# A change to a kernel

A Trainium2 kernel in Tile for eight cores. Each change is traced through the code before it is run; then its result is given, and at the end why.

## The inputs

From the reference program:

~~~python
kernel_name = 'mk_macaron_d1_jaxref_r8_098fc4'
~~~

The reference program's inputs, by name, type and shape, before any split over the cores:

~~~text
L0_attn_x: bfloat16 [1, 2048, 128]
L0_attn_W_qkv: bfloat16 [384, 128]
L0_attn_b_qkv: bfloat16 [384]
L0_ffn_group_centroids: bfloat16 [8, 128]
L0_ffn_expert_centroids: bfloat16 [32, 128]
L0_ffn_bias: bfloat16 [32]
L0_ffn_wg: bfloat16 [32, 128, 256]
L0_ffn_wu: bfloat16 [32, 128, 256]
L0_ffn_wd: bfloat16 [32, 256, 128]
L0_ffn_sg: bfloat16 [128, 256]
L0_ffn_su: bfloat16 [128, 256]
L0_ffn_sd: bfloat16 [256, 128]
~~~

## The kernel

This version passes the check below. Parts that the changes do not touch are left out, as marked.

~~~python
import numpy as np
import concourse.bass as bass
import concourse.tile as tile
from concourse import mybir
F32 = mybir.dt.float32
BF = mybir.dt.bfloat16
ALU = mybir.AluOpType
ACT = mybir.ActivationFunctionType
AX = mybir.AxisListType
ET = mybir.EngineType
GROUPS = [list(range(8))]
T, D, E, H = 2048, 128, 32, 256
NP = E // 2
CAP = 320.0
GATE0 = 4
def input_shard_spec():
    return {}
def _tables():
    inv = (1.0 / 10000.0 ** (np.arange(0, 8, 2, dtype=np.float32) / np.float32(8))).astype(np.float32)
    ang = np.arange(T, dtype=np.float32)[:, None] * inv[None, :]
    cos = np.cos(ang).astype(np.float32)
    sin = np.sin(ang).astype(np.float32)
    p = np.arange(128)
    i = p % 8
    cosT = cos[:, i % 4].T
    sinT = sin[:, i % 4].T * np.where(i < 4, -1.0, 1.0)[:, None]
    pc = np.zeros((8, 128, 528), np.float32)
    for c in range(8):
        for t in range(2):
            lo = t * 1024 + c * 128
            pc[c, :, t * 256:t * 256 + 128] = cosT[:, lo:lo + 128]
            pc[c, :, t * 256 + 128:t * 256 + 256] = sinT[:, lo:lo + 128]
        pc[c, :, 512:520] = (np.arange(8) < c)[None, :]
        pc[c, :, 520:528] = pc[c, :, 512:520] / 128
    sh = np.zeros((128, 128 * 3 + 16 + 4), np.float32)
    sh[:, 0:128] = np.eye(128)
    sh[:, 128:256] = (p[:, None] <= p[None, :])
    sh[p ^ 4, 256 + p] = 1.0
    sh[:, 384:400] = (p[:, None] // 8 == np.arange(16)[None, :])
    sh[:, 400:404] = ((p[:, None] // 8) % 4 == np.arange(4)[None, :])
    return pc, sh
def kernel(tc, ins, outs):
# ... lines 43 to 49 left out
    with tc.sbuf_pool(name="const", bufs=1) as cp, \
         tc.sbuf_pool(name="work", bufs=2) as wp, \
         tc.tile_pool(name="dram", bufs=1, space=bass.MemoryType.DRAM) as dram, \
         tc.psum_pool(name="ps", bufs=1) as pp:
        uid = [0]
        def ps(tag, bufs, nm, shape=(128, 512), dt=F32):
            uid[0] += 1
            return pp.tile(list(shape), dt, tag=tag, bufs=bufs, name="%s_%d" % (nm, uid[0]))
        def psM(nm, **kw):
            return ps("M", 2, nm, **kw)
        def wt(shape, dt, nm, bufs=2):
            uid[0] += 1
            return wp.tile(list(shape), dt, name="%s_%d" % (nm, uid[0]), tag=nm, bufs=bufs)
        xb = cp.tile([128, 2, D], BF, name="xb")
        sh = cp.tile([128, 404], F32, name="sh")
        nc.sync.dma_start(out=sh[:], in_=sh_dram[:, :])
        nc.scalar.dma_start(out=xb[:].unsqueeze(2), in_=x_in[0].rearrange("(t c p) d -> p t c d", t=2, p=128)[:, :, bass.ds(pid, 1), :])
        cent = cp.tile([40, D], BF, name="cent")
        nc.sync.dma_start(out=cent[0:8, :], in_=ins["L0_ffn_group_centroids"][:, :])
        nc.sync.dma_start(out=cent[8:40, :], in_=ins["L0_ffn_expert_centroids"][:, :])
        pc = cp.tile([128, 528], F32, name="pc")
        nc.scalar.dma_start(out=pc[:], in_=pc_dram[bass.ds(pid, 1), :, :].rearrange("o p f -> p (o f)"))
        wg = cp.tile([128, E, H], BF, name="wg")
        wu = cp.tile([128, E, H], BF, name="wu")
        wd = cp.tile([128, E, 2, D], BF, name="wd")
        sg = cp.tile([128, H], BF, name="sg")
        su = cp.tile([128, H], BF, name="su")
        sd = cp.tile([128, 2, D], BF, name="sd")
        bias_bc = cp.tile([128, E], BF, name="bias_bc")
        wqn = cp.tile([128, 3, D], BF, name="wqn")
        bcol = cp.tile([128, 2], BF, name="bcol")
        vb = cp.tile([128, D], BF, name="vb")
        flight = []
        def load(m, lo, hi):
# ... lines 84 to 91 left out
            if 6 < len(flight) < 18:
                tc.add_manual_dep(i.ins, flight[-5].ins.name, mybir.DependencyInfo(mybir.DependencyClass.Sync, mybir.DependencyReason.DATA),
# ... lines 94 to 117 left out
        with tc.manual_schedule(engines={ET.PE, ET.Activation, ET.DVE, ET.Pool}):
            junk = cp.tile([128, 2], F32, name="junk")
            nc.vector.memset(junk[:], 0.0)
            nc.scalar.activation(out=junk[:, 0:1], in_=junk[:, 1:2], func=ACT.Silu)
            ones_b = cp.tile([128, 128], BF, name="ones_b")
            nc.vector.memset(ones_b[:], 1.0)
            nhalf = cp.tile([128, 4], F32, name="nhalf")
            nc.vector.memset(nhalf[:], -0.5)
            zz = cp.tile([128, 128], BF, name="zz")
            nc.vector.memset(zz[:], 0.0)
            n128 = cp.tile([128, 1], BF, name="n128")
            nc.vector.memset(n128[:], 1.0 / 128)
            id32 = sh[:, 0:128]
            shb = cp.tile([128, 384], BF, name="shb")
# ... lines 132 to 135 left out
            priorb = cp.tile([128, 8], BF, name="priorb")
            prior = pc[:, 512:520]
            cT = cp.tile([128, 40], F32, name="cT")
            def centroids():
                c32 = cp.tile([40, D], F32, name="c32")
                csq = cp.tile([40, D], F32, name="csq")
                css = cp.tile([40, 1], F32, name="css")
                crn = cp.tile([40, 1], F32, name="crn")
                nc.vector.tensor_copy(out=c32[:], in_=cent[:])
                nc.vector.tensor_tensor(out=csq[:], in0=c32[:], in1=c32[:], op=ALU.mult)
                nc.vector.tensor_reduce(out=css[:], in_=csq[:], axis=AX.X, op=ALU.add)
                nc.vector.tensor_scalar(out=css[:], in0=css[:], scalar1=1e-24, scalar2=None, op0=ALU.max)
                yield
                nc.gpsimd.tensor_tensor(out=crn[:], in0=css[:], in1=nhalf[0:40, 0:1], op=ALU.pow)
                yield
                nc.vector.tensor_scalar(out=c32[:], in0=c32[:], scalar1=crn[:, 0:1], scalar2=None, op0=ALU.mult)
                pt = psM("pcT")
                nc.tensor.transpose(out=pt[:, 0:40], in_=c32[:], identity=sh[0:40, 0:40])
                nc.vector.tensor_copy(out=cT[:], in_=pt[:, 0:40])
                yield
            class S:
                pass
            st = {(f, t): S() for f in range(2) for t in range(2)}
            for k in st:
                st[k].xT = st[k].gated = st[k].opened = False
                st[k].left = NP + 1
                st[k].hs = []
                st[k].gbat = st[k].acc = None
                st[k].done = False
            st[(0, 0)].x, st[(0, 1)].x = xb[:, 0, :], xb[:, 1, :]
            cnts, states = [], []
            clock = [0, 0]
            def hold_pool(n):
                clock[1] = max(clock[1], clock[0] + n)
            def lnorm(x, norm, dt):
                s6 = wt([128, 6], F32, "s6")
                mv = wt([128, 2], F32, "mv")
                lt = wt([128, 2], F32, "lt")
                lr = wt([128, 2], F32, "lr")
                nc.vector.bn_stats(out=s6[:], in_=x)
                nc.vector.bn_aggr(out=mv[:], in_=s6[:])
                nc.vector.tensor_scalar(out=lt[:, 0:1], in0=mv[:, 1:2], scalar1=1e-5, scalar2=None, op0=ALU.add)
                nc.gpsimd.tensor_tensor(out=lr[:, 0:1], in0=lt[:, 0:1], in1=nhalf[:, 0:1], op=ALU.pow)
                if norm:
                    rc = wt([128, 1], F32, "rc")
                    nc.vector.reciprocal(out=rc[:], in_=lt[:, 0:1])
                    nc.vector.scalar_tensor_tensor(out=rc[:], in0=mv[:, 1:2], scalar=float(D), in1=rc[:], op0=ALU.mult, op1=ALU.mult)
                    nc.vector.tensor_scalar(out=lt[:, 1:2], in0=rc[:], scalar1=1e-24, scalar2=None, op0=ALU.max)
                yield 3
                xl = wt([128, D], dt, "xl%d" % norm)
                nc.vector.tensor_scalar(out=xl[:], in0=x, scalar1=mv[:, 0:1], scalar2=lr[:, 0:1], op0=ALU.subtract, op1=ALU.mult)
                if norm:
                    nc.gpsimd.tensor_tensor(out=lr[:, 1:2], in0=lt[:, 1:2], in1=nhalf[:, 0:1], op=ALU.pow)
                yield 2
                return xl, lr
            def router(f, t):
                s = st[(f, t)]
                xl, lr = yield from lnorm(s.x, 1, F32)
                pxt = psM("pxt")
                nc.tensor.transpose(out=pxt[:, 0:128], in_=xl[:], identity=id32)
                s.xTb = wt([128, 128], BF, "xTb")[:]
                xT32 = wt([128, 128], F32, "xT32")
                nc.vector.tensor_copy(out=s.xTb, in_=pxt[:, 0:128])
                nc.scalar.copy(out=xT32[:], in_=pxt[:, 0:128])
                s.xT = True
                yield 2
                prt = psM("prt")
                nc.tensor.matmul(prt[:, 0:40], lhsT=xT32[:], rhs=cT[:], start=True, stop=True)
                v8 = wt([128, 8], F32, "v8")
                gm = wt([128, 8], F32, "gm")
                es = wt([128, E], F32, "es")
                m8 = wt([128, 8], F32, "m8")
                sel = wt([128, E], BF, "sel", 3)
                nc.vector.max(out=v8[:], in_=prt[:, 0:8])
                nc.vector.scalar_tensor_tensor(out=es[:], in0=prt[:, 8:40], scalar=lr[:, 1:2], in1=bias_bc[:], op0=ALU.mult, op1=ALU.add)
                nc.vector.tensor_scalar(out=gm[:], in0=prt[:, 0:8], scalar1=v8[:, 3:4], scalar2=-1e9, op0=ALU.is_lt, op1=ALU.mult)
                nc.vector.tensor_tensor(out=es[:].rearrange("p (g k) -> p g k", k=4), in0=es[:].rearrange("p (g k) -> p g k", k=4),
                                        in1=gm[:].unsqueeze(2).broadcast_to([128, 8, 4]), op=ALU.add)
                nc.vector.max(out=m8[:], in_=es[:])
                nc.vector.tensor_scalar(out=sel[:], in0=es[:], scalar1=m8[:, 3:4], scalar2=None, op0=ALU.is_ge)
                nb = wt([128, 1], F32, "nb")
                nc.vector.tensor_scalar(out=nb[:], in0=m8[:, 0:1], scalar1=-0.5, scalar2=None, op0=ALU.mult)
                yield 2
                pcn = psM("pcn")
                nc.tensor.matmul(pcn[:, 0:E], lhsT=ones_b[:], rhs=sel[:], start=True, stop=True)
                cnt = wt([128, E], BF, "cnt")
                nc.vector.tensor_copy(out=cnt[:], in_=pcn[:, 0:E])
                hold_pool(10)
                th = wt([128, E], F32, "th")
                nc.scalar.activation(out=th[:], in_=es[:], func=ACT.Tanh, scale=0.5, bias=nb[:, 0:1])
                every = wt([128, 8, E], BF, "every", 3)
                with tc.collective(replica_groups=GROUPS, shared_outs=[every[:]], sems=1) as cc:
                    (recv,) = cc.sems
                    cc.remote_dma_broadcast_einops(every[:], cnt[:], remote_sem=recv, repeat="R p f -> S p R f")
                    cc.wait_inc(recv, 16, acquire=[every[:]])
                yield 2
                den = wt([128, E], F32, "den")
                ex = wt([128, E], F32, "ex")
                z = wt([128, 1], F32, "z")
# ... lines 235 to 238 left out
                nc.vector.tensor_reduce(out=z[:], in_=ex[:], axis=AX.X, op=ALU.add)
                nc.vector.reciprocal(out=z[:], in_=z[:])
                nc.vector.tensor_scalar(out=ex[:], in0=ex[:], scalar1=z[:, 0:1], scalar2=None, op0=ALU.mult)
                yield 4
                pos = psM("pos")
                terms = [(priorb[:, r:r + 1], every[:, r, :]) for r in range(8)]
                if t == 1:
                    terms += [(n128[:], cnts[f][:, r, :]) for r in range(8)]
                else:
                    cnts.append(every)
                nc.tensor.matmul(pos[:, 0:E], lhsT=caus, rhs=sel[:], start=True, stop=False, skip_group_check=True)
                for n, (w, ev) in enumerate(terms):
                    nc.tensor.matmul(pos[:, 0:E], lhsT=w.broadcast_to([128, 128]), rhs=ev, start=False, stop=(n == len(terms) - 1), skip_group_check=True)
                s.gate = wt([128, E], F32, "gate")[:]
                s.gateb = wt([128, E], BF, "gateb")[:]
                nc.vector.scalar_tensor_tensor(out=s.gateb, in0=pos[:, 0:E], scalar=CAP, in1=ex[:], op0=ALU.is_le, op1=ALU.mult)
                nc.vector.scalar_tensor_tensor(out=s.gate, in0=pos[:, 0:E], scalar=CAP, in1=ex[:], op0=ALU.is_le, op1=ALU.mult)
                yield 2
                s.gated = True
                spread(s, 0, 14)
                yield 1
            def router0(cents):
                x = xb
                s6 = wt([128, 2, 6], F32, "s6j")
                mv = wt([128, 2, 2], F32, "mvj")
# ... lines 264 to 277 left out
                xl = wt([128, 2, D], F32, "xlj")
                pxt = psM("pxt")
                for i in range(2):
                    nc.vector.tensor_scalar(out=xl[:, i, :], in0=x[:, i, :], scalar1=mv[:, i, 0:1], scalar2=lr[:, i:i + 1], op0=ALU.subtract, op1=ALU.mult)
                    nc.tensor.transpose(out=pxt[:, i * 128:(i + 1) * 128], in_=xl[:, i, :], identity=id32)
                xTb = wt([128, 256], BF, "xTbj")
                xT32 = wt([128, 256], F32, "xT32j")
                nc.scalar.copy(out=xT32[:], in_=pxt[:, 0:256])
                nc.vector.tensor_copy(out=xTb[:], in_=pxt[:, 0:256])
                next(cents)
                for i in range(2):
                    st[(0, i)].xTb = xTb[:, i * 128:(i + 1) * 128]
                    st[(0, i)].xT = True
                prt = psM("prt")
                for i in range(2):
                    nc.tensor.matmul(prt[:, i * 40:(i + 1) * 40], lhsT=xT32[:, i * 128:(i + 1) * 128], rhs=cT[:], start=True, stop=True)
# ... lines 294 to 339 left out
                nc.vector.reciprocal(out=z[:], in_=z[:])
                nc.vector.tensor_tensor(out=ex[:], in0=ex[:], in1=z[:].unsqueeze(2).broadcast_to([128, 2, E]), op=ALU.mult)
                yield GATE0
                pos = psM("pos")
                for i in range(2):
                    pi = pos[:, i * E:(i + 1) * E]
                    terms = [(priorb[:, r:r + 1].broadcast_to([128, 128]), every[:, r, i, :]) for r in range(8)]
                    if i == 1:
                        terms += [(n128[:].broadcast_to([128, 128]), every[:, r, 0, :]) for r in range(8)]
                    nc.tensor.matmul(pi, lhsT=caus, rhs=sel[:, i, :], start=True, stop=False, skip_group_check=True)
                    for n, (w, ev) in enumerate(terms):
                        nc.tensor.matmul(pi, lhsT=w, rhs=ev, start=False, stop=(n == len(terms) - 1), skip_group_check=True)
                gate = wt([128, 2, E], F32, "gatej")
                gateb = wt([128, 2, E], BF, "gatebj")
                posv = pos[:, 0:64].rearrange("p (i e) -> p i e", i=2)
                nc.vector.scalar_tensor_tensor(out=gateb[:], in0=posv, scalar=CAP, in1=ex[:], op0=ALU.is_le, op1=ALU.mult)
                nc.vector.scalar_tensor_tensor(out=gate[:], in0=posv, scalar=CAP, in1=ex[:], op0=ALU.is_le, op1=ALU.mult)
                yield 1
                for i in range(2):
                    st[(0, i)].gate, st[(0, i)].gateb = gate[:, i, :], gateb[:, i, :]
                    st[(0, i)].gated = True
                yield 1
                spread(st[(0, 1)], 16, 26)
            def spread(s, lo, after):
                pgt = psM("pgt", shape=(128, 1024), dt=BF)
                nc.tensor.transpose(out=pgt[0:E, 0:128], in_=s.gateb, identity=idb)
                gT = wt([E, 128], BF, "gT")
                nc.vector.tensor_copy(out=gT[:], in_=pgt[0:E, 0:128])
                uid[0] += 1
                gdr = dram.tile([E, 128], BF, name="gdr%d" % uid[0])
                nc.sync.dma_start(out=gdr[:], in_=gT[:])
                s.gb = wt([128, E, 128], BF, "gb")
                for c in range(lo, E, 8):
                    nc.sync.dma_start(out=s.gb[:, c:c + 8, :], in_=gdr[c:c + 8, :].unsqueeze(0).broadcast_to([128, 8, 128]))
                s.gblo = lo
                s.gbat = clock[0] + after
            WT = cp.tile([128, 5, D], BF, name="WT")
            Bc = cp.tile([128, 2, 2, 128], F32, name="Bc")
            def prep():
                nc.vector.tensor_copy(out=priorb[:], in_=pc[:, 520:528])
                yield 5
                bc32 = cp.tile([128, 4], F32, name="bc32")
                pw = psM("pw")
                nc.tensor.matmul(pw[:, 0:2], lhsT=perm, rhs=bcol[:], start=True, stop=True)
                nc.vector.tensor_copy(out=bc32[:, 2:4], in_=pw[:, 0:2])
                nc.vector.tensor_copy(out=bc32[:, 0:2], in_=bcol[:])
                yield 16
                pw = psM("pw")
                for j in range(2):
                    nc.tensor.matmul(pw[:, j * 128:(j + 1) * 128], lhsT=wqn[:, j, :], rhs=idb, start=True, stop=True)
                    nc.tensor.matmul(pw[:, (2 + j) * 128:(3 + j) * 128], lhsT=wqn[:, j, :], rhs=perm, start=True, stop=True)
                nc.scalar.copy(out=WT[:, 0:4, :], in_=pw[:].rearrange("p (j d) -> p j d", j=4))
                yield 2
                pw = psM("pw")
                nc.tensor.matmul(pw[:, 0:128], lhsT=wqn[:, 2, :], rhs=idb, start=True, stop=True)
                nc.scalar.copy(out=WT[:, 4, :], in_=pw[:, 0:128])
                yield 1
                for t in range(2):
                    cs, sn = pc[:, t * 256:t * 256 + 128], pc[:, t * 256 + 128:t * 256 + 256]
                    for j in range(2):
                        tmp = wt([128, 128], F32, "btmp")
                        nc.gpsimd.tensor_tensor(out=Bc[:, t, j, :], in0=cs, in1=bc32[:, j:j + 1].broadcast_to([128, 128]), op=ALU.mult)
                        nc.gpsimd.tensor_tensor(out=tmp[:], in0=sn, in1=bc32[:, 2 + j:3 + j].broadcast_to([128, 128]), op=ALU.mult)
                        nc.gpsimd.tensor_tensor(out=Bc[:, t, j, :], in0=Bc[:, t, j, :], in1=tmp[:], op=ALU.add)
                        yield 2
            def attention(t):
                x1 = st[(0, t)].y
                xa, _ = yield from lnorm(x1[:], 0, BF)
                pxa = psM("pxa", shape=(128, 1024), dt=BF)
                nc.tensor.transpose(out=pxa[:, 0:128], in_=xa[:], identity=idb)
                xaT = wt([128, 128], BF, "xaT")
                nc.vector.tensor_copy(out=xaT[:], in_=pxa[:, 0:128])
                yield 2
                pq = psM("pq")
                for j in (1, 3, 0, 2):
                    nc.tensor.matmul(pq[:, j * 128:(j + 1) * 128], lhsT=WT[:, j, :], rhs=xaT[:], start=True, stop=True)
                pv = psM("pv")
                nc.tensor.matmul(pv[:, 0:128], lhsT=xaT[:], rhs=WT[:, 4, :], start=True, stop=True)
                cs = pc[:, t * 256:t * 256 + 128].unsqueeze(1).broadcast_to([128, 2, 128])
                sn = pc[:, t * 256 + 128:t * 256 + 256].unsqueeze(1).broadcast_to([128, 2, 128])
                t1 = wt([128, 2, 128], F32, "t1")
                t2 = wt([128, 2, 128], F32, "t2")
                qk = wt([128, 2, 128], BF, "qk")
                v = wt([128, D], BF, "v")
                nc.vector.tensor_tensor(out=t1[:], in0=pq[:, 0:256].rearrange("p (j t) -> p j t", j=2), in1=cs, op=ALU.mult)
                nc.gpsimd.tensor_tensor(out=t1[:], in0=t1[:], in1=Bc[:, t, :, :], op=ALU.add)
                nc.vector.tensor_tensor(out=t2[:], in0=pq[:, 256:512].rearrange("p (j t) -> p j t", j=2), in1=sn, op=ALU.mult)
                nc.vector.tensor_tensor(out=v[:], in0=pv[:, 0:128], in1=vb[:], op=ALU.add)
                yield 1
                nc.vector.tensor_tensor(out=qk[:, 1, :], in0=t1[:, 1, :], in1=t2[:, 1, :], op=ALU.add)
                nc.vector.tensor_tensor(out=qk[:, 0, :], in0=t1[:, 0, :], in1=t2[:, 0, :], op=ALU.add)
                yield 1
                pk = psM("pk", shape=(128, 1024), dt=BF)
                nc.tensor.transpose(out=pk[:, 0:128], in_=qk[:, 1, :], identity=idb)
                ktm = wt([128, D], BF, "ktm")
                nc.scalar.copy(out=ktm[:], in_=pk[:, 0:128])
                kTm = wt([128, 4, 128], BF, "kTm")
                for j in range(4):
                    nc.scalar.activation(out=kTm[:, j, :], in_=qk[:, 1, :], func=ACT.Copy, scale=qm[:, j:j + 1])
                yield 1
                pS = psM("pS")
                nc.tensor.matmul(pS[:, 0:128], lhsT=ktm[:], rhs=v[:], start=True, stop=True)
                hold_pool(10)
                Sm = wt([128, 16, 8], F32, "Sm")
                Sc = wt([128, 8], F32, "Sc")
                nc.vector.tensor_tensor(out=Sm[:], in0=pS[:, 0:128].rearrange("p (h k) -> p h k", k=8), in1=hmb, op=ALU.mult)
                nc.vector.tensor_reduce(out=Sc[:], in_=Sm[:].rearrange("p h k -> p k h"), axis=AX.X, op=ALU.add)
                Sev = wt([128, 8, 8], F32, "Sev")
                with tc.collective(replica_groups=GROUPS, shared_outs=[Sev[:]], sems=1) as cc:
                    (recv,) = cc.sems
                    cc.remote_dma_broadcast_einops(Sev[:], Sc[:], remote_sem=recv, repeat="R p f -> S p R f")
                    cc.wait_inc(recv, 16, acquire=[Sev[:]])
                yield 1
                sc = wt([128, 4, 4, 128], BF, "sc", 1)
                caus4 = caus.unsqueeze(1).broadcast_to([128, 4, 128])
                for qd in range(4):
                    psc = psM("psc")
                    rows = slice(qd * 32, qd * 32 + 32)
                    for j in range(4):
                        nc.tensor.matmul(psc[:, j * 128:(j + 1) * 128], lhsT=kTm[rows, j, :], rhs=qk[rows, 0, :], start=True, stop=True)
                    pv4 = psc[:].rearrange("p (j t) -> p j t", j=4)
                    if qd % 2 == 1:
                        scu = wt([128, 4, 128], BF, "scu")
                        nc.scalar.copy(out=scu[:], in_=pv4)
                        nc.gpsimd.affine_select(out=sc[:, qd, :, :], in_=scu[:], pattern=[[0, 4], [1, 128]], base=0, channel_multiplier=-1,
                                                compare_op=ALU.is_ge, fill=0.0)
                    else:
                        nc.vector.tensor_tensor(out=sc[:, qd, :, :], in0=pv4, in1=caus4, op=ALU.mult)
                    yield 1
                po = ps("Y", 2, "po")
                nc.tensor.matmul(po[:, 0:128], lhsT=zz[:, 0:128], rhs=zz[:, 0:128], start=True, stop=False, skip_group_check=True)
                for h in range(16):
                    nc.tensor.matmul(po[:, h * 8:h * 8 + 8], lhsT=sc[:, h // 4, h % 4, :], rhs=v[:, h * 8:h * 8 + 8],
                                     start=False, stop=False, skip_group_check=True)
                Spm = wt([128, 8, 8], F32, "Spm")
                Spr = wt([128, 8], F32, "Spr")
                nc.vector.tensor_tensor(out=Spm[:], in0=Sev[:], in1=prior.unsqueeze(2).broadcast_to([128, 8, 8]), op=ALU.mult)
                if t == 1:
                    nc.vector.tensor_tensor(out=Spm[:], in0=Spm[:], in1=states[0][:], op=ALU.add)
                else:
                    states.append(Sev)
                nc.vector.tensor_reduce(out=Spr[:], in_=Spm[:].rearrange("p r k -> p k r"), axis=AX.X, op=ALU.add)
                Spx = wt([128, 16, 8], BF, "Spx")
                nc.vector.tensor_tensor(out=Spx[:], in0=hmb, in1=Spr[:].unsqueeze(1).broadcast_to([128, 16, 8]), op=ALU.mult)
                yield 1
                nc.tensor.matmul(po[:, 0:128], lhsT=qk[:, 0, :], rhs=Spx[:].rearrange("p h k -> p (h k)"), start=False, stop=True, skip_group_check=True)
                x2 = wt([128, D], F32, "x2")
                nc.vector.tensor_tensor(out=x2[:], in0=po[:, 0:128], in1=x1[:], op=ALU.add)
                st[(1, t)].x = x2[:]
                hold_pool(6)
                yield 1
            def finish(f, t):
                s = st[(f, t)]
                s.y = wt([128, D], F32 if f == 0 else BF, "y%d" % f)
                base = s.x
                if s.acc is not None:
                    tf = wt([128, D], F32, "tf")
                    nc.vector.scalar_tensor_tensor(out=tf[:], in0=s.acc[:], scalar=0.5, in1=s.x, op0=ALU.mult, op1=ALU.add)
                    base = tf[:]
                nc.vector.scalar_tensor_tensor(out=s.y[:], in0=s.py[:, 0:128], scalar=0.5, in1=base, op0=ALU.mult, op1=ALU.add)
            def half(t):
                while not st[(0, t)].done:
                    yield 1
                finish(0, t)
                yield 1
                yield from attention(t)
                yield from router(1, t)
                while not st[(1, t)].done:
                    yield 1
                finish(1, t)
                oall = cp.tile([128, 8, D], BF, name="oall%d" % t)
                with tc.collective(replica_groups=GROUPS, shared_outs=[oall[:]], sems=1) as cc:
                    (recv,) = cc.sems
                    cc.remote_dma_broadcast_einops(oall[:], st[(1, t)].y[:], remote_sem=recv, repeat="R p f -> S p R f")
                    cc.wait_inc(recv, 16, acquire=[oall[:]])
                nc.sync.dma_start(out=out[0, t * 1024:(t + 1) * 1024, :].rearrange("(r p) d -> p r d", p=128), in_=oall[:])
            chains = []
            def tick():
                clock[0] += 1
                assert clock[0] < 2000
                for c in list(chains):
                    c[1] -= 1
                    if c[1] <= 0:
                        try:
                            c[1] = next(c[0])
                        except StopIteration:
                            chains.remove(c)
            class U:
                def __init__(self, f, t, p):
                    self.f, self.t, self.p = f, t, p
                    self.s = st[(f, t)]
                    self.n = 1 if p < 0 else 2
                    self.kind = None
                    self.pe = False
            nmode = [0]
            def emit_gb(u):
                pb = psM("pb")
                for k in range(2):
                    e = 2 * u.p + k
                    nc.tensor.matmul(pb[:, k * 128:(k + 1) * 128], lhsT=u.s.gateb[:, e:e + 1].broadcast_to([128, 128]), rhs=idb, start=True, stop=True)
                gb = wt([128, 2, 128], BF, "gbp", 4)
                nc.scalar.copy(out=gb[:], in_=pb[:, 0:256].rearrange("p (k t) -> p k t", k=2))
                u.gb = gb[:]
            def emit_xg(u):
                u.xg = wt([128, 2, 128], BF, "xg", 4)
                eng = nc.vector if clock[0] < clock[1] else nc.gpsimd
                eng.tensor_tensor(out=u.xg[:], in0=u.gb, in1=u.s.xTb.unsqueeze(1).broadcast_to([128, 2, 128]), op=ALU.mult)
            def wslice(w, ws, u, k, j):
                return ws[:, j::2] if u.p < 0 else w[:, 2 * u.p + k, j::2]
            def emit_g(u):
                pg = ps("G", 2, "pg")
                for k in range(u.n):
                    for j in range(2):
                        nc.tensor.matmul(pg[:, (k * 2 + j) * 128:(k * 2 + j + 1) * 128], lhsT=wslice(wg, sg, u, k, j), rhs=u.s.xTb, start=True, stop=True)
                u.sl = wt([128, 512], BF, "sl", 4)
                nc.scalar.activation(out=u.sl[:, 0:u.n * 256], in_=pg[:, 0:u.n * 256], func=ACT.Silu)
            def emit_u(u):
                pu = ps("B", 2, "pu")
                for k in range(u.n):
                    for j in range(2):
                        nc.tensor.matmul(pu[:, (k * 2 + j) * 128:(k * 2 + j + 1) * 128], lhsT=wslice(wu, su, u, k, j),
                                         rhs=u.xg[:, k, :] if u.kind == "E" else u.s.xTb, start=True, stop=True)
                u.h = wt([128, 2, 2, 128], BF, "h" + u.kind, NP + 2 if u.kind == "D" else 4)
                w = u.n * 256
                hv = u.h[:].rearrange("p k j t -> p (k j t)")[:, 0:w]
                nmode[0] += 1
                if nmode[0] % (3 if u.kind == "E" else 4) == 1:
                    ub = wt([128, 512], BF, "ub")
                    nc.scalar.copy(out=ub[:, 0:w], in_=pu[:, 0:w])
                    nc.vector.tensor_tensor(out=hv, in0=ub[:, 0:w], in1=u.sl[:, 0:w], op=ALU.mult)
                else:
                    nc.vector.tensor_tensor(out=hv, in0=pu[:, 0:w], in1=u.sl[:, 0:w], op=ALU.mult)
            def closed(s):
                s.left -= 1
                if s.left == 2:
                    hold_pool(8)
                if s.left == 0:
                    s.done = True
            def emit_d(u):
                s = u.s
                if u.kind == "D":
                    s.hs.append(u)
                    return
                if not s.opened:
                    s.py = ps("Y", 2, "py")
                for k in range(u.n):
                    for j in range(2):
                        nc.tensor.matmul(s.py[:, 0:128], lhsT=u.h[:, k, j, :], rhs=sd[:, j, :] if u.p < 0 else wd[:, 2 * u.p + k, j, :],
                                         start=(not s.opened), stop=(s.left == 1 and k == u.n - 1 and j == 1), skip_group_check=True)
                        s.opened = True
                closed(s)
            def emit_dD(u):
                s = u.s
                pd = psM("pd")
                for k in range(2):
                    for j in range(2):
                        nc.tensor.matmul(pd[:, k * 128:(k + 1) * 128], lhsT=u.h[:, k, j, :], rhs=wd[:, 2 * u.p + k, j, :], start=(j == 0), stop=(j == 1))
                ndd[0] += 1
                u.yb = None
                if ndd[0] % 3 != 0:
                    u.yb = wt([128, 2, 128], BF, "yb", 4)
                    for k in range(2):
                        e = 2 * u.p + k
# ... lines 603 to 612 left out
            def emit_acc(u):
                s = u.s
                if u.yb is not None:
                    for k in range(2):
                        nc.tensor.matmul(s.py[:, 0:128], lhsT=idb, rhs=u.yb[:, k, :], start=False, stop=(s.left == 1 and k == 1), skip_group_check=True)
                closed(s)
            ndd = [0]
            accq = []
            def drain(limit):
                while accq:
                    emit_acc(accq.pop(0))
                for k in sorted(st):
                    s = st[k]
                    while s.gated and s.hs and limit > 0:
                        accq.append(s.hs.pop(0))
                        emit_dD(accq[-1])
                        limit -= 1
                if limit > 9:
                    drain_end()
            def drain_end():
                while accq:
                    emit_acc(accq.pop(0))
# ... lines 635 to 637 left out
            def ready(u):
                while not u.s.xT:
                    tick()
            def decide(u):
                if u.kind is None:
                    s = u.s
                    if u.p < 0:
                        u.kind = "S"
                    elif not s.gated:
                        u.kind = "D"
                    else:
                        u.kind = "E"
                        if s.gbat is not None and clock[0] >= s.gbat and 2 * u.p >= s.gblo:
                            u.gb = s.gb[:, 2 * u.p:2 * u.p + 2, :]
                        else:
                            emit_gb(u)
                            u.pe = True
            N = len(order)
            cents = centroids()
            next(cents)
            r0 = router0(cents)
            next(r0)
            for u in order[0:2]:
                decide(u)
                emit_g(u)
            next(r0)
            chains += [[r0, 1], [half(0), 0], [half(1), 0], [prep(), 0]]
            for n, u in enumerate(order):
                for m in range(n, min(N, n + 4)):
                    if order[m].s.xT:
                        decide(order[m])
                    else:
                        break
                for m in range(n, min(N, n + 3)):
                    if order[m].kind == "E" and not hasattr(order[m], "xg"):
                        emit_xg(order[m])
                if not hasattr(u, "sl"):
                    ready(u)
                    decide(u)
                    emit_g(u)
                if n + 1 < N and order[n + 1].s.xT and not hasattr(order[n + 1], "sl"):
                    decide(order[n + 1])
                    emit_g(order[n + 1])
                tick()
                emit_u(u)
                tick()
                if n >= 2:
                    emit_d(order[n - 2])
                drain(1)
            for u in order[-2:]:
                tick()
                emit_d(u)
            drain(99)
            while chains:
                tick()
~~~

## The check

Each version is built for the chip and then run in the instruction-level simulator with its race detector on. The run must end, and the outputs must be finite and agree with the reference within bounds. A version can fail by a data race, a semaphore race, a deadlock, NaN or inf, wrong values, a read of memory that it has not written, or a refusal by the build. The simulator fills memory that was never written with NaN and refuses most reads of bytes that still belong to an earlier tile. Tile gives a tile its slot at its first write; tiles of one tag take their slots in the order in which the code first writes them, while other ready work may be reordered; a deadlock over slots is found when the kernel is built.

## Change 1, to the kernel above

~~~diff
--- before.py
+++ after.py
@@ -12,7 +12,7 @@
 T, D, E, H = 2048, 128, 32, 256
 NP = E // 2
 CAP = 320.0
-GATE0 = 4
+GATE0 = 5
 def input_shard_spec():
     return {}
 def _tables():
@@ -164,6 +164,13 @@
                 st[k].done = False
             st[(0, 0)].x, st[(0, 1)].x = xb[:, 0, :], xb[:, 1, :]
             cnts, states = [], []
+            held = [0]
+            def lock():
+                while held[0]:
+                    yield 1
+                held[0] = 1
+            def unlock():
+                held[0] = 0
             clock = [0, 0]
             def hold_pool(n):
                 clock[1] = max(clock[1], clock[0] + n)
@@ -181,26 +188,31 @@
                     nc.vector.reciprocal(out=rc[:], in_=lt[:, 0:1])
                     nc.vector.scalar_tensor_tensor(out=rc[:], in0=mv[:, 1:2], scalar=float(D), in1=rc[:], op0=ALU.mult, op1=ALU.mult)
                     nc.vector.tensor_scalar(out=lt[:, 1:2], in0=rc[:], scalar1=1e-24, scalar2=None, op0=ALU.max)
-                yield 3
+                yield 4
                 xl = wt([128, D], dt, "xl%d" % norm)
                 nc.vector.tensor_scalar(out=xl[:], in0=x, scalar1=mv[:, 0:1], scalar2=lr[:, 0:1], op0=ALU.subtract, op1=ALU.mult)
                 if norm:
                     nc.gpsimd.tensor_tensor(out=lr[:, 1:2], in0=lt[:, 1:2], in1=nhalf[:, 0:1], op=ALU.pow)
-                yield 2
+                yield 3
                 return xl, lr
             def router(f, t):
                 s = st[(f, t)]
                 xl, lr = yield from lnorm(s.x, 1, F32)
+                yield from lock()
                 pxt = psM("pxt")
                 nc.tensor.transpose(out=pxt[:, 0:128], in_=xl[:], identity=id32)
+                yield 2
                 s.xTb = wt([128, 128], BF, "xTb")[:]
                 xT32 = wt([128, 128], F32, "xT32")
                 nc.vector.tensor_copy(out=s.xTb, in_=pxt[:, 0:128])
                 nc.scalar.copy(out=xT32[:], in_=pxt[:, 0:128])
+                unlock()
                 s.xT = True
-                yield 2
+                yield 3
+                yield from lock()
                 prt = psM("prt")
                 nc.tensor.matmul(prt[:, 0:40], lhsT=xT32[:], rhs=cT[:], start=True, stop=True)
+                yield 2
                 v8 = wt([128, 8], F32, "v8")
                 gm = wt([128, 8], F32, "gm")
                 es = wt([128, E], F32, "es")
@@ -209,18 +221,22 @@
                 nc.vector.max(out=v8[:], in_=prt[:, 0:8])
                 nc.vector.scalar_tensor_tensor(out=es[:], in0=prt[:, 8:40], scalar=lr[:, 1:2], in1=bias_bc[:], op0=ALU.mult, op1=ALU.add)
                 nc.vector.tensor_scalar(out=gm[:], in0=prt[:, 0:8], scalar1=v8[:, 3:4], scalar2=-1e9, op0=ALU.is_lt, op1=ALU.mult)
+                unlock()
                 nc.vector.tensor_tensor(out=es[:].rearrange("p (g k) -> p g k", k=4), in0=es[:].rearrange("p (g k) -> p g k", k=4),
                                         in1=gm[:].unsqueeze(2).broadcast_to([128, 8, 4]), op=ALU.add)
                 nc.vector.max(out=m8[:], in_=es[:])
                 nc.vector.tensor_scalar(out=sel[:], in0=es[:], scalar1=m8[:, 3:4], scalar2=None, op0=ALU.is_ge)
                 nb = wt([128, 1], F32, "nb")
                 nc.vector.tensor_scalar(out=nb[:], in0=m8[:, 0:1], scalar1=-0.5, scalar2=None, op0=ALU.mult)
-                yield 2
+                yield 3
+                yield from lock()
                 pcn = psM("pcn")
                 nc.tensor.matmul(pcn[:, 0:E], lhsT=ones_b[:], rhs=sel[:], start=True, stop=True)
+                yield 2
                 cnt = wt([128, E], BF, "cnt")
                 nc.vector.tensor_copy(out=cnt[:], in_=pcn[:, 0:E])
-                hold_pool(10)
+                unlock()
+                hold_pool(14)
                 th = wt([128, E], F32, "th")
                 nc.scalar.activation(out=th[:], in_=es[:], func=ACT.Tanh, scale=0.5, bias=nb[:, 0:1])
                 every = wt([128, 8, E], BF, "every", 3)
@@ -228,7 +244,7 @@
                     (recv,) = cc.sems
                     cc.remote_dma_broadcast_einops(every[:], cnt[:], remote_sem=recv, repeat="R p f -> S p R f")
                     cc.wait_inc(recv, 16, acquire=[every[:]])
-                yield 2
+                yield 3
                 den = wt([128, E], F32, "den")
                 ex = wt([128, E], F32, "ex")
                 z = wt([128, 1], F32, "z")
@@ -239,7 +255,8 @@
                 nc.vector.tensor_reduce(out=z[:], in_=ex[:], axis=AX.X, op=ALU.add)
                 nc.vector.reciprocal(out=z[:], in_=z[:])
                 nc.vector.tensor_scalar(out=ex[:], in0=ex[:], scalar1=z[:, 0:1], scalar2=None, op0=ALU.mult)
-                yield 4
+                yield 6
+                yield from lock()
                 pos = psM("pos")
                 terms = [(priorb[:, r:r + 1], every[:, r, :]) for r in range(8)]
                 if t == 1:
@@ -249,15 +266,17 @@
                 nc.tensor.matmul(pos[:, 0:E], lhsT=caus, rhs=sel[:], start=True, stop=False, skip_group_check=True)
                 for n, (w, ev) in enumerate(terms):
                     nc.tensor.matmul(pos[:, 0:E], lhsT=w.broadcast_to([128, 128]), rhs=ev, start=False, stop=(n == len(terms) - 1), skip_group_check=True)
+                yield 2
                 s.gate = wt([128, E], F32, "gate")[:]
                 s.gateb = wt([128, E], BF, "gateb")[:]
                 nc.vector.scalar_tensor_tensor(out=s.gateb, in0=pos[:, 0:E], scalar=CAP, in1=ex[:], op0=ALU.is_le, op1=ALU.mult)
                 nc.vector.scalar_tensor_tensor(out=s.gate, in0=pos[:, 0:E], scalar=CAP, in1=ex[:], op0=ALU.is_le, op1=ALU.mult)
+                unlock()
                 yield 2
                 s.gated = True
-                spread(s, 0, 14)
-                yield 1
-            def router0(cents):
+                yield from spread(s, 0, 18)
+                yield 1
+            def router0(cents, prepg):
                 x = xb
                 s6 = wt([128, 2, 6], F32, "s6j")
                 mv = wt([128, 2, 2], F32, "mvj")
@@ -285,6 +304,7 @@
                 nc.scalar.copy(out=xT32[:], in_=pxt[:, 0:256])
                 nc.vector.tensor_copy(out=xTb[:], in_=pxt[:, 0:256])
                 next(cents)
+                next(prepg)
                 for i in range(2):
                     st[(0, i)].xTb = xTb[:, i * 128:(i + 1) * 128]
                     st[(0, i)].xT = True
@@ -340,6 +360,7 @@
                 nc.vector.reciprocal(out=z[:], in_=z[:])
                 nc.vector.tensor_tensor(out=ex[:], in0=ex[:], in1=z[:].unsqueeze(2).broadcast_to([128, 2, E]), op=ALU.mult)
                 yield GATE0
+                yield from lock()
                 pos = psM("pos")
                 for i in range(2):
                     pi = pos[:, i * E:(i + 1) * E]
@@ -349,22 +370,27 @@
                     nc.tensor.matmul(pi, lhsT=caus, rhs=sel[:, i, :], start=True, stop=False, skip_group_check=True)
                     for n, (w, ev) in enumerate(terms):
                         nc.tensor.matmul(pi, lhsT=w, rhs=ev, start=False, stop=(n == len(terms) - 1), skip_group_check=True)
+                yield 2
                 gate = wt([128, 2, E], F32, "gatej")
                 gateb = wt([128, 2, E], BF, "gatebj")
                 posv = pos[:, 0:64].rearrange("p (i e) -> p i e", i=2)
                 nc.vector.scalar_tensor_tensor(out=gateb[:], in0=posv, scalar=CAP, in1=ex[:], op0=ALU.is_le, op1=ALU.mult)
                 nc.vector.scalar_tensor_tensor(out=gate[:], in0=posv, scalar=CAP, in1=ex[:], op0=ALU.is_le, op1=ALU.mult)
+                unlock()
                 yield 1
                 for i in range(2):
                     st[(0, i)].gate, st[(0, i)].gateb = gate[:, i, :], gateb[:, i, :]
                     st[(0, i)].gated = True
                 yield 1
-                spread(st[(0, 1)], 16, 26)
+                yield from spread(st[(0, 1)], 16, 30)
             def spread(s, lo, after):
+                yield from lock()
                 pgt = psM("pgt", shape=(128, 1024), dt=BF)
                 nc.tensor.transpose(out=pgt[0:E, 0:128], in_=s.gateb, identity=idb)
+                yield 2
                 gT = wt([E, 128], BF, "gT")
                 nc.vector.tensor_copy(out=gT[:], in_=pgt[0:E, 0:128])
+                unlock()
                 uid[0] += 1
                 gdr = dram.tile([E, 128], BF, name="gdr%d" % uid[0])
                 nc.sync.dma_start(out=gdr[:], in_=gT[:])
@@ -377,23 +403,11 @@
             Bc = cp.tile([128, 2, 2, 128], F32, name="Bc")
             def prep():
                 nc.vector.tensor_copy(out=priorb[:], in_=pc[:, 520:528])
-                yield 5
                 bc32 = cp.tile([128, 4], F32, name="bc32")
                 pw = psM("pw")
                 nc.tensor.matmul(pw[:, 0:2], lhsT=perm, rhs=bcol[:], start=True, stop=True)
                 nc.vector.tensor_copy(out=bc32[:, 2:4], in_=pw[:, 0:2])
                 nc.vector.tensor_copy(out=bc32[:, 0:2], in_=bcol[:])
-                yield 16
-                pw = psM("pw")
-                for j in range(2):
-                    nc.tensor.matmul(pw[:, j * 128:(j + 1) * 128], lhsT=wqn[:, j, :], rhs=idb, start=True, stop=True)
-                    nc.tensor.matmul(pw[:, (2 + j) * 128:(3 + j) * 128], lhsT=wqn[:, j, :], rhs=perm, start=True, stop=True)
-                nc.scalar.copy(out=WT[:, 0:4, :], in_=pw[:].rearrange("p (j d) -> p j d", j=4))
-                yield 2
-                pw = psM("pw")
-                nc.tensor.matmul(pw[:, 0:128], lhsT=wqn[:, 2, :], rhs=idb, start=True, stop=True)
-                nc.scalar.copy(out=WT[:, 4, :], in_=pw[:, 0:128])
-                yield 1
                 for t in range(2):
                     cs, sn = pc[:, t * 256:t * 256 + 128], pc[:, t * 256 + 128:t * 256 + 256]
                     for j in range(2):
@@ -401,20 +415,41 @@
                         nc.gpsimd.tensor_tensor(out=Bc[:, t, j, :], in0=cs, in1=bc32[:, j:j + 1].broadcast_to([128, 128]), op=ALU.mult)
                         nc.gpsimd.tensor_tensor(out=tmp[:], in0=sn, in1=bc32[:, 2 + j:3 + j].broadcast_to([128, 128]), op=ALU.mult)
                         nc.gpsimd.tensor_tensor(out=Bc[:, t, j, :], in0=Bc[:, t, j, :], in1=tmp[:], op=ALU.add)
-                        yield 2
+                yield 45
+                yield from lock()
+                pw = psM("pw")
+                for j in range(2):
+                    nc.tensor.matmul(pw[:, j * 128:(j + 1) * 128], lhsT=wqn[:, j, :], rhs=idb, start=True, stop=True)
+                    nc.tensor.matmul(pw[:, (2 + j) * 128:(3 + j) * 128], lhsT=wqn[:, j, :], rhs=perm, start=True, stop=True)
+                yield 2
+                nc.scalar.copy(out=WT[:, 0:4, :], in_=pw[:].rearrange("p (j d) -> p j d", j=4))
+                unlock()
+                yield 1
+                yield from lock()
+                pw = psM("pw")
+                nc.tensor.matmul(pw[:, 0:128], lhsT=wqn[:, 2, :], rhs=idb, start=True, stop=True)
+                yield 2
+                nc.scalar.copy(out=WT[:, 4, :], in_=pw[:, 0:128])
+                unlock()
+                yield 1
             def attention(t):
                 x1 = st[(0, t)].y
                 xa, _ = yield from lnorm(x1[:], 0, BF)
+                yield from lock()
                 pxa = psM("pxa", shape=(128, 1024), dt=BF)
                 nc.tensor.transpose(out=pxa[:, 0:128], in_=xa[:], identity=idb)
+                yield 2
                 xaT = wt([128, 128], BF, "xaT")
                 nc.vector.tensor_copy(out=xaT[:], in_=pxa[:, 0:128])
-                yield 2
-                pq = psM("pq")
+                unlock()
+                yield 3
+                pq = ps("B", 2, "pq")
                 for j in (1, 3, 0, 2):
                     nc.tensor.matmul(pq[:, j * 128:(j + 1) * 128], lhsT=WT[:, j, :], rhs=xaT[:], start=True, stop=True)
+                yield from lock()
                 pv = psM("pv")
                 nc.tensor.matmul(pv[:, 0:128], lhsT=xaT[:], rhs=WT[:, 4, :], start=True, stop=True)
+                yield 2
                 cs = pc[:, t * 256:t * 256 + 128].unsqueeze(1).broadcast_to([128, 2, 128])
                 sn = pc[:, t * 256 + 128:t * 256 + 256].unsqueeze(1).broadcast_to([128, 2, 128])
                 t1 = wt([128, 2, 128], F32, "t1")
@@ -425,24 +460,31 @@
                 nc.gpsimd.tensor_tensor(out=t1[:], in0=t1[:], in1=Bc[:, t, :, :], op=ALU.add)
                 nc.vector.tensor_tensor(out=t2[:], in0=pq[:, 256:512].rearrange("p (j t) -> p j t", j=2), in1=sn, op=ALU.mult)
                 nc.vector.tensor_tensor(out=v[:], in0=pv[:, 0:128], in1=vb[:], op=ALU.add)
-                yield 1
+                unlock()
+                yield 3
                 nc.vector.tensor_tensor(out=qk[:, 1, :], in0=t1[:, 1, :], in1=t2[:, 1, :], op=ALU.add)
                 nc.vector.tensor_tensor(out=qk[:, 0, :], in0=t1[:, 0, :], in1=t2[:, 0, :], op=ALU.add)
-                yield 1
+                yield 3
+                yield from lock()
                 pk = psM("pk", shape=(128, 1024), dt=BF)
                 nc.tensor.transpose(out=pk[:, 0:128], in_=qk[:, 1, :], identity=idb)
+                yield 1
                 ktm = wt([128, D], BF, "ktm")
                 nc.scalar.copy(out=ktm[:], in_=pk[:, 0:128])
+                unlock()
                 kTm = wt([128, 4, 128], BF, "kTm")
                 for j in range(4):
                     nc.scalar.activation(out=kTm[:, j, :], in_=qk[:, 1, :], func=ACT.Copy, scale=qm[:, j:j + 1])
-                yield 1
+                yield 2
+                yield from lock()
                 pS = psM("pS")
                 nc.tensor.matmul(pS[:, 0:128], lhsT=ktm[:], rhs=v[:], start=True, stop=True)
-                hold_pool(10)
+                yield 2
+                hold_pool(12)
                 Sm = wt([128, 16, 8], F32, "Sm")
                 Sc = wt([128, 8], F32, "Sc")
                 nc.vector.tensor_tensor(out=Sm[:], in0=pS[:, 0:128].rearrange("p (h k) -> p h k", k=8), in1=hmb, op=ALU.mult)
+                unlock()
                 nc.vector.tensor_reduce(out=Sc[:], in_=Sm[:].rearrange("p h k -> p k h"), axis=AX.X, op=ALU.add)
                 Sev = wt([128, 8, 8], F32, "Sev")
                 with tc.collective(replica_groups=GROUPS, shared_outs=[Sev[:]], sems=1) as cc:
@@ -452,25 +494,26 @@
                 yield 1
                 sc = wt([128, 4, 4, 128], BF, "sc", 1)
                 caus4 = caus.unsqueeze(1).broadcast_to([128, 4, 128])
-                for qd in range(4):
-                    psc = psM("psc")
-                    rows = slice(qd * 32, qd * 32 + 32)
-                    for j in range(4):
-                        nc.tensor.matmul(psc[:, j * 128:(j + 1) * 128], lhsT=kTm[rows, j, :], rhs=qk[rows, 0, :], start=True, stop=True)
-                    pv4 = psc[:].rearrange("p (j t) -> p j t", j=4)
-                    if qd % 2 == 1:
+                scs = []
+                def evac(qd):
+                    pv4 = scs[qd][:].rearrange("p (j t) -> p j t", j=4)
+                    if qd % 2 == 0:
                         scu = wt([128, 4, 128], BF, "scu")
                         nc.scalar.copy(out=scu[:], in_=pv4)
                         nc.gpsimd.affine_select(out=sc[:, qd, :, :], in_=scu[:], pattern=[[0, 4], [1, 128]], base=0, channel_multiplier=-1,
                                                 compare_op=ALU.is_ge, fill=0.0)
                     else:
                         nc.vector.tensor_tensor(out=sc[:, qd, :, :], in0=pv4, in1=caus4, op=ALU.mult)
+                for qd in range(4):
+                    yield from lock()
+                    scs.append(psM("psc"))
+                    rows = slice(qd * 32, qd * 32 + 32)
+                    for j in range(4):
+                        nc.tensor.matmul(scs[qd][:, j * 128:(j + 1) * 128], lhsT=kTm[rows, j, :], rhs=qk[rows, 0, :], start=True, stop=True)
+                    yield 2
+                    evac(qd)
+                    unlock()
                     yield 1
-                po = ps("Y", 2, "po")
-                nc.tensor.matmul(po[:, 0:128], lhsT=zz[:, 0:128], rhs=zz[:, 0:128], start=True, stop=False, skip_group_check=True)
-                for h in range(16):
-                    nc.tensor.matmul(po[:, h * 8:h * 8 + 8], lhsT=sc[:, h // 4, h % 4, :], rhs=v[:, h * 8:h * 8 + 8],
-                                     start=False, stop=False, skip_group_check=True)
                 Spm = wt([128, 8, 8], F32, "Spm")
                 Spr = wt([128, 8], F32, "Spr")
                 nc.vector.tensor_tensor(out=Spm[:], in0=Sev[:], in1=prior.unsqueeze(2).broadcast_to([128, 8, 8]), op=ALU.mult)
@@ -481,12 +524,18 @@
                 nc.vector.tensor_reduce(out=Spr[:], in_=Spm[:].rearrange("p r k -> p k r"), axis=AX.X, op=ALU.add)
                 Spx = wt([128, 16, 8], BF, "Spx")
                 nc.vector.tensor_tensor(out=Spx[:], in0=hmb, in1=Spr[:].unsqueeze(1).broadcast_to([128, 16, 8]), op=ALU.mult)
-                yield 1
+                yield 3
+                po = ps("Y", 2, "po")
+                nc.tensor.matmul(po[:, 0:128], lhsT=zz[:, 0:128], rhs=zz[:, 0:128], start=True, stop=False, skip_group_check=True)
+                for h in range(16):
+                    nc.tensor.matmul(po[:, h * 8:h * 8 + 8], lhsT=sc[:, h // 4, h % 4, :], rhs=v[:, h * 8:h * 8 + 8],
+                                     start=False, stop=False, skip_group_check=True)
                 nc.tensor.matmul(po[:, 0:128], lhsT=qk[:, 0, :], rhs=Spx[:].rearrange("p h k -> p (h k)"), start=False, stop=True, skip_group_check=True)
+                yield 2
                 x2 = wt([128, D], F32, "x2")
                 nc.vector.tensor_tensor(out=x2[:], in0=po[:, 0:128], in1=x1[:], op=ALU.add)
                 st[(1, t)].x = x2[:]
-                hold_pool(6)
+                hold_pool(8)
                 yield 1
             def finish(f, t):
                 s = st[(f, t)]
@@ -563,7 +612,7 @@
                 w = u.n * 256
                 hv = u.h[:].rearrange("p k j t -> p (k j t)")[:, 0:w]
                 nmode[0] += 1
-                if nmode[0] % (3 if u.kind == "E" else 4) == 1:
+                if nmode[0] % 3 == 1 if u.kind == "E" and not u.pe else (u.f == 1 and nmode[0] % 4 == 1):
                     ub = wt([128, 512], BF, "ub")
                     nc.scalar.copy(out=ub[:, 0:w], in_=pu[:, 0:w])
                     nc.vector.tensor_tensor(out=hv, in0=ub[:, 0:w], in1=u.sl[:, 0:w], op=ALU.mult)
@@ -572,7 +621,7 @@
             def closed(s):
                 s.left -= 1
                 if s.left == 2:
-                    hold_pool(8)
+                    hold_pool(10)
                 if s.left == 0:
                     s.done = True
             def emit_d(u):
@@ -596,7 +645,7 @@
                         nc.tensor.matmul(pd[:, k * 128:(k + 1) * 128], lhsT=u.h[:, k, j, :], rhs=wd[:, 2 * u.p + k, j, :], start=(j == 0), stop=(j == 1))
                 ndd[0] += 1
                 u.yb = None
-                if ndd[0] % 3 != 0:
+                if ndd[0] % 2 == 0:
                     u.yb = wt([128, 2, 128], BF, "yb", 4)
                     for k in range(2):
                         e = 2 * u.p + k
@@ -655,13 +704,14 @@
             N = len(order)
             cents = centroids()
             next(cents)
-            r0 = router0(cents)
+            prepg = prep()
+            r0 = router0(cents, prepg)
             next(r0)
             for u in order[0:2]:
                 decide(u)
                 emit_g(u)
             next(r0)
-            chains += [[r0, 1], [half(0), 0], [half(1), 0], [prep(), 0]]
+            chains += [[r0, 1], [half(0), 0], [half(1), 0], [prepg, 45]]
             for n, u in enumerate(order):
                 for m in range(n, min(N, n + 4)):
                     if order[m].s.xT:
@@ -683,6 +733,7 @@
                 tick()
                 if n >= 2:
                     emit_d(order[n - 2])
+                tick()
                 drain(1)
             for u in order[-2:]:
                 tick()
~~~

### Trace

1. Hunks in order.
- `GATE0` goes 4 to 5, a tick count.
- New `held`, `lock()`, `unlock()`: Python state at trace time only.
- `lnorm` and `router`: longer yields. `pxt`, `prt`, `pcn`, `pos` (tag M, 2 banks) are now split into write, `yield 2`, read, inside the lock.
- `router0` takes `prepg` and calls `next(prepg)`; its `pos` is split in the same way.
- `spread` becomes a generator; `pgt` is split.
- `prep`: bias part and `Bc` run first, then `yield 45`, then `WT`.
- `attention`: `pq` moves from tag M to tag B; the others are split under the lock; `evac` swaps the parity of the ACT/Pool and DVE paths; `po` (tag Y) moves after `Spx`.
- `emit_u` mode, hold counts, `ndd` parity and the `prepg` chain entry change; one more `tick()` per unit.

2. Bank total. Tags M, G, B and Y have 2 bufs each, which makes 8 banks. `pq` is [128,512] F32, one bank, and fits a B slot. No SBUF tile is added. Space is unchanged.

3. Lock as Python. Can a chain wait for ever? `while held[0]: yield 1` polls once per tick. Holders: `router` (pxt, prt, pcn, pos), `router0` pos, `spread`, two in `prep`, and `attention` pxa, pv, pk, pS and four psc. Each path from `lock()` reaches its `unlock()` through only `yield 1` or `yield 2`. No holder locks twice: `router` calls `unlock()` and `yield 2` before `yield from spread(s, 0, 18)`, and `router0` likewise. After `unlock()`, a chain passes a yield before locking again, so a waiter later in `chains` gets it in the same tick, and an earlier one on the next. There is no trace-time livelock; the total is about 3 × 68 ticks plus waits, far below 2000.

4. M slots under manual order. Between `pos` matmuls and the reads at +2 ticks, the main loop may trace `emit_gb` and `emit_dD`. Example: a chain holds bank a; `emit_gb` writes `pb` in bank b and `nc.scalar.copy(out=gb[:]...` follows at once; the next `pb` needs a slot whose last reader is already earlier in the traced order, bank b. At most one chain holds M over a yield, so one bank always cycles. This needs slots to come from those free rather than in strict rotation, and slots are allocated from a free pool. `emit_dD`'s evacuation is partly left out; its `yb` or accumulator is made within the same call as far as printed. No cycle in tag M follows from the printed lines.

5. Does a reader of the locked tile ever depend on something later on PE? `gT` reads only `pgt`; `cnt` reads `pcn`; `v` reads `pv` and `vb`; `WT` copies read `pw`. `sc` reads `psc` plus the sc slot. All are fed by earlier instructions. Closed.

6. `pq` in tag B. It is written before `yield from lock()`, so it is held during the wait plus 2 ticks. Can both B slots be `pq`? Then `pu` in `emit_u` would stall PE, and the DVE multiply that waits for it stands before the `pq` reads in the trace, a real deadlock. It would take `half(0)` and `half(1)` in that short window together. Each reaches it about 13 ticks after its own `done`. `order` is left out; if the (0,0) units come before the (0,1) units, 17 units at 3 ticks separate them by about 50 ticks. `spread(st[(0, 1)], 16, 30)`, used only for the second tile's pairs from 8 on, suits such an order. With one `pq`, `pu` cycles the other slot, its reader being traced in the same `emit_u`. Possible only with an order not shown.

7. `sc` has 1 buf and `po` comes after all evacuations, now also after `Spx`. From `done`, sc's first write is near tick 30 and `po` near 45. A second attention starting within about 15 ticks would make Pool's `affine_select` wait on a slot freed by `po` matmuls that stand later in the trace. The same separation of about 50 ticks answers this; it is a narrowed margin, not a shown overlap.

8. Tag Y. `py00`, `py01`, then `po0` after `finish(0, 0)` has read py00; `x2` frees `po0` before `router(1, 0)` sets xT, so `py10` opens later. `po1` comes after `finish(0, 1)`. At most two are live. The move shortens `po`'s life.

9. `prep` first part. `emit_g(u)` for `order[0:2]` follows the first `next(r0)` and needs `u.s.xTb`, so the `pxt` section, and `next(prepg)` with it, ran in that first step. `priorb` is copied from `pc`, a loaded tile. `perm` comes from the `shb` lines, left out but before all chains. `bcol` is filled in the left-out loads, which precede the manual block; PE only waits for that DMA. `pw` is a third M tile after `pxt` and possibly `pcT`, both already read in traced order. `btmp` has 2 bufs and 4 uses, all on Pool in order, each released by the add that follows. `Bc` is written long before `attention`.

10. `WT` before its read. `[prepg, 45]` resumes at tick 45; the two locked parts end near tick 51 plus lock waits. `attention(0)` needs (0,0)'s 17 closures: at least 17 units at three ticks, with `emit_d` two units behind, so about tick 55, then 1 + 7 for `finish` and `lnorm`, + 2 + 3 to the `pq` matmuls. That is near 68. If lock waits pushed `prep` past that, the read would be of unwritten memory, yet at ticks 45 to 68 few chains contend. Written first.

11. `pS` and `ktm`: `ktm` is copied by ACT, then `unlock()`, then `kTm`, `yield 2`, then the `pS` matmul reads it. `evac`: even quadrants use ACT then Pool `affine_select` on SBUF `scu`; Pool touches no PSUM. `scs[qd]` exists before `evac(qd)`. `caus4` is unchanged. Legal.

12. `emit_u` condition: parses as `(nmode % 3 == 1) if E and not u.pe else (f == 1 and ...)`. `u.pe` defaults to False in `U`. Both branches write all of `hv`. Fine.

13. `ndd % 2 == 0`: `u.yb` is set or None; `emit_acc` tests `is not None`; the accumulator is folded in by `finish` when `s.acc is not None`. The last closer may lack `stop`; the group has `skip_group_check=True`, and the Trainium skill says last_mm has no observable effect on the chip. The adding lines are left out. `emit_acc` needs `s.py`; the first `yb` now comes at the second deferred unit, later than before, so opening is not made tighter.

14. Extra `tick()` before `drain(1)`: `finish` may run there, but `done` needs `left == 0`, after every acc of the state. With three ticks per unit, router latency of about 25 ticks makes about 9 D units, within the 18 `hD` slots, even with some lock waiting.

15. `spread` sets `s.gbat` only after its yields; until then `decide` sees None and takes `emit_gb`. `s.gb` is assigned and its DMAs traced before `gbat`. `gb` has 2 bufs and three uses in time order. Closed.

16. Collectives keep one semaphore and one wait each; `cnt` and `Sc` are written before their broadcasts. `states[0]` and `cnts` are appended by the earlier tile first.

17. Weighing. No certain fault was found. The riskiest new access is `pq` held in tag B across the lock wait, closed by `pu`'s immediate read in `emit_u` and by the tile stagger; the single-buffer `sc` comes second, and the hidden `order` leaves a deadlock as the main alternative. The forecast is that the version passes.

Verdict before the run: it passes the check (chance of passing: 77 in 100).

### Result

The version passed the check.

## Why change 1 passed

A near version deadlocked:

~~~text
concourse.bass_interp.DeadlockException: Deadlock detected!
Tile pv_349_1404 (needed by I-1405, InstMatmult from kernel.py::425) is waiting for a slot of tag 'M' of pool 'ps' (bufs=2); all of that tag's slots are held by pos_347_1389, pq_348_1399.
If the tiles on a line above must be live at the same time, raise bufs= for their tag or give some of them another tag.
Core 0, ins I-1407, InstMatmult from kernel.py::576 deadlocked waiting for instruction I-1405, InstMatmult from kernel.py::425 to start in instruction I-1407
Core 0, ins I-1408, InstMatmult from kernel.py::576 deadlocked waiting for instruction I-1407, InstMatmult from kernel.py::576 to start in instruction I-1408
[cut]
~~~

From that version to this one (the hunks that bear on the fault; 15 others are left out):

~~~diff
--- before.py
+++ after.py
@@ -165,4 +165,11 @@
             st[(0, 0)].x, st[(0, 1)].x = xb[:, 0, :], xb[:, 1, :]
             cnts, states = [], []
+            held = [0]
+            def lock():
+                while held[0]:
+                    yield 1
+                held[0] = 1
+            def unlock():
+                held[0] = 0
             clock = [0, 0]
             def hold_pool(n):
@@ -361,4 +377,5 @@
                 nc.vector.scalar_tensor_tensor(out=gateb[:], in0=posv, scalar=CAP, in1=ex[:], op0=ALU.is_le, op1=ALU.mult)
                 nc.vector.scalar_tensor_tensor(out=gate[:], in0=posv, scalar=CAP, in1=ex[:], op0=ALU.is_le, op1=ALU.mult)
+                unlock()
                 yield 1
                 for i in range(2):
@@ -368,4 +385,5 @@
                 yield from spread(st[(0, 1)], 16, 30)
             def spread(s, lo, after):
+                yield from lock()
                 pgt = psM("pgt", shape=(128, 1024), dt=BF)
                 nc.tensor.transpose(out=pgt[0:E, 0:128], in_=s.gateb, identity=idb)
@@ -455,4 +485,5 @@
                 Sc = wt([128, 8], F32, "Sc")
                 nc.vector.tensor_tensor(out=Sm[:], in0=pS[:, 0:128].rearrange("p (h k) -> p h k", k=8), in1=hmb, op=ALU.mult)
+                unlock()
                 nc.vector.tensor_reduce(out=Sc[:], in_=Sm[:].rearrange("p h k -> p k h"), axis=AX.X, op=ALU.add)
                 Sev = wt([128, 8, 8], F32, "Sev")
@@ -475,4 +506,5 @@
                         nc.vector.tensor_tensor(out=sc[:, qd, :, :], in0=pv4, in1=caus4, op=ALU.mult)
                 for qd in range(4):
+                    yield from lock()
                     scs.append(psM("psc"))
                     rows = slice(qd * 32, qd * 32 + 32)
~~~

The easiest place to break is tag `M`: two banks, shared by every chain's `pxt`, `pos`, `pv` and `psc` and by the main loop's `pb` and `pd`, while the change puts `yield 2` between a matmul and its read. PE keeps its written order, so if chains hold both banks across a yield, the next `M` matmul waits for a read that stands later in the trace.

The near version did this. Its message says that `pv_349_1404` needs a slot of tag `M` with bufs=2 and that `pos_347_1389` and `pq_348_1399` hold both. `pq` is read only after `pv` and its `yield 2`, and a `pos` was still unread beside it. PE stopped at I-1405, and the next matmul, I-1407, waited behind it. The numbers 347, 348 and 349 follow one another, and `uid` also counts the gate tiles made just before `pos` is read, so that read stands later in the trace than `pv`. That its engine was held there by work waiting for PE is likely; the printed part does not show it.

Two sets of lines prevent it. `pq = ps("B", 2, "pq")` takes the tile that spans the `pv` section out of `M`. `yield from lock()` before `pos` and before `pv`, with `unlock()` after the last PSUM read, lets one chain at a time hold an `M` bank over a yield, so the second bank serves the main loop, whose `pb` is read at once by `nc.scalar.copy`. The deciding rule comes from the message and the code: tiles live together in a tag may not exceed its bufs.

On a chip. No chip run of this version is shown, and a pass in the simulator leaves that open.

The trace in hindsight. The forecast was right. Step 4 decided it: "At most one chain holds M over a yield, so one bank always cycles". Step 3 showed that each `lock()` reaches its `unlock()`, and step 2's four tags of 2 bufs do make 8 banks. One printed sentence is false when counted in ticks, step 8's "The move shortens `po`'s life": the old code read `po` one `yield 1` after its first matmuls, and the new code reads it after `yield 2`. Step 8's count of at most two live Y tiles does not rest on it.

Step 6 saw that `pq` is held in B during the lock wait, but closed it on a guess about `order`, which is left out. Steps 7, 10 and 14 also rest on estimated ticks, and step 13 on the hidden part of `emit_dD`. The pass settles, for this one order, the doubts over B slots, the single `sc` buffer and `WT` being written before `pq` reads it; other orders are not run.

To carry over. When a change puts other traced work between a PSUM matmul and its read, count for each tag how many tiles all chains together can hold at that point, and name the line that keeps one slot free for whatever the main loop writes next.
